# A change to a kernel

A Trainium2 kernel in raw Bass. Each change is traced through the code before it is run; then its result is given, and at the end why.

## The inputs

From the reference program:

~~~python
kernel_name = 'mk_conv_preact_d1_conv_nchw512_abde29'
_drawn_inputs = setup_inputs
def setup_inputs(seed: int = 0):
    np.random.seed(seed)
    _w = jnp.asarray
    def _rec_inputs():
        import jax
        import jax.numpy as jnp
        _gk = jax.random.key(seed)
        x = -8.268e-05 + 0.9999 * jax.random.normal(jax.random.fold_in(_gk, 1), (32, 512, 56, 56), jnp.float32)
        return x
    x = _rec_inputs()
    def _L0_conv_setup():
        import jax, jax.numpy as jnp
        import numpy as np
        B, C, H, W = (32, 512, 56, 56)
        key = jax.random.key(seed)
        k1, k2, k3 = jax.random.split(key, 3)
        x = jax.random.normal(k1, (B, C, H, W), dtype=jnp.float32)
        scale = 1.0 / np.sqrt(C)
        W1 = jax.random.normal(k2, (C, C), dtype=jnp.float32) * scale
        W3 = jax.random.normal(k3, (C, C), dtype=jnp.float32) * scale
        return {'x': x, 'W1': W1, 'W3': W3}
    _L0_conv_all = _L0_conv_setup()
    _L0_conv_in = {k: v for k, v in _L0_conv_all.items() if k in ('W1', 'W3', )}
    del _L0_conv_all
    return {
        "x": x,
        "L0_conv_W1": _L0_conv_in["W1"],
        "L0_conv_W3": _L0_conv_in["W3"],
    }
def setup_inputs(seed=0):
    import zlib
    import numpy as np
    out = dict(_drawn_inputs(seed))
    spreads = {}
    factors = {'L0_conv_W3': 7.162}
    for name, (base, spread) in spreads.items():
        noise = np.random.default_rng([zlib.crc32(name.encode()), seed]).standard_normal(out[name].shape)
        drawn = base * np.exp(spread * noise) if base else spread * noise
        out[name] = jnp.asarray(drawn.astype(out[name].dtype))
    for name, factor in factors.items():
        out[name] = (out[name] * factor).astype(out[name].dtype)
    return out
~~~

## The kernel

This version passes the check below.

~~~python
from contextlib import ExitStack
import concourse.bass as bass
from concourse import mybir
F32 = mybir.dt.float32
FP8 = mybir.dt.float8e4
I32 = mybir.dt.int32
ALU = mybir.AluOpType
ACT = mybir.ActivationFunctionType
AX = mybir.AxisListType
P = 128
GROUPS = 32
GN_EPS = 1e-5
PEAK_MARGIN = 0.5
CONTROL_FLOOR = 1.0
CONTROL_DEFAULT = 1.2
SUBSET = 96
XCHUNK = 448
MEAN_ROW = 512
XR = 3
IN_PLACE = (0, 1)
KEPT_X = (2, 3)
LOAD_ORDER = (2, 0, 1, 3)
RELU_ORDER = (0, 1, 2, 3)
KEEP_ORDER = (0, 1, 2, 3)
class Steps:
    def __init__(self, eng, sem):
        self.eng, self.sem, self.done = eng, sem, 0
    def step(self, ins):
        self.done += 1
        ins.then_inc(self.sem, 1)
    def wait(self, back=0):
        if self.done > back:
            self.eng.wait_ge(self.sem, self.done - back)
def gated_sparsifier(nc, x, w1, w3, out):
    B, C, H, W = x.shape
    HW = H * W
    T = C // P
    HALF = HW // 2
    PER_GROUP = C // GROUPS
    NBLK = -(-HW // P)
    LAST_W = HW - P * (NBLK - 1)
    NT = -(-NBLK // 2)
    NX = HW // XCHUNK
    NM = -(-HW // MEAN_ROW)
    MEAN_COLS = MEAN_ROW // P
    GROUP_T = (0, 3, 6, 9, NT)
    NG = len(GROUP_T) - 1
    GBLK = [min(2 * t, NBLK) for t in GROUP_T]
    GPIX = [min(P * b, HW) for b in GBLK]
    GMAX = max(GPIX[g + 1] - GPIX[g] for g in range(NG))
    SUMS = ((0, 2), (2, 3), (3, 4))
    NS = len(SUMS)
    PIECES = ((0, HALF // 2), (HALF // 2, HALF), (HALF, HW))
    assert T == 4 and NBLK == 25 and LAST_W == 64 and NX * XCHUNK == HW and NM == 7 and GMAX == 832
    x_tiles = x.rearrange("b (t p) h w -> b p t (h w)", p=P)
    out_tiles = out.rearrange("b (t p) h w -> b p t (h w)", p=P)
    with ExitStack() as ctx:
        def sb(name, shape, dt=F32):
            return ctx.enter_context(nc.sbuf_tensor(name, shape, dt))
        def ps(name, shape):
            return ctx.enter_context(nc.psum_tensor(name, shape, F32))
        def sem(name):
            return ctx.enter_context(nc.semaphore(name))
        xs = sb("xs", [P, XR, T, HW])
        rs = sb("rs", [P, 2, len(KEPT_X), HW])
        wt = sb("wt", [P, 2, T, C])
        junk = sb("junk", [P, HW], FP8)
        rows = sb("rows", [P, C])
        control_sb = rows[:, :]
        mean_rows = rows[:, 0:MEAN_ROW]
        ident = sb("ident", [P, P])
        group_avg = sb("group_avg", [P, P])
        group_pick = sb("group_pick", [P, P])
        group_of = sb("group_of", [P, 8])
        row_group = sb("row_group", [P, 8])
        row_tile = sb("row_tile", [P, T])
        sel = sb("sel", [P, T, 32])
        chan_avg = sb("chan_avg", [P, 63])
        row_pick = sb("row_pick", [P, NM])
        row_part = sb("row_part", [P, 2])
        ones = sb("ones", [P, 1])
        half_neg = sb("half_neg", [P, T])
        squares = sb("squares", [P, T + 2])
        row_sum = sb("row_sum", [P, 1])
        row_mean = sb("row_mean", [P, T])
        gst = sb("gst", [P, 2, T])
        gsq = sb("gsq", [P, T])
        gvar = sb("gvar", [P, T])
        geps = sb("geps", [P, T])
        rstd = sb("rstd", [P, T])
        shift = sb("shift", [P, T])
        rsum = sb("rsum", [P, T])
        peak = sb("peak", [P, T])
        margin = sb("margin", [P, T])
        fails = sb("fails", [P, T])
        flag = sb("flag", [1, 1], I32)
        fpeak = sb("fpeak", [P, T])
        fmargin = sb("fmargin", [P, T])
        fkeep = sb("fkeep", [P, T])
        max_and_mean = sb("max_and_mean", [P, NM * MEAN_COLS, 2])
        diff = sb("diff", [P, NBLK])
        absd = sb("absd", [P, NBLK])
        bb = sb("bb", [P, NBLK])
        ymax_parts = sb("ymax_parts", [P, T, NG])
        ymax = sb("ymax", [P, T])
        pooled = sb("pooled", [P, T, NS])
        logits = sb("logits", [P, 2 * T])
        exp_neg = sb("exp_neg", [P, T])
        den = sb("den", [P, T])
        control1 = sb("control1", [P, T])
        c3_high = sb("c3_high", [P, T])
        c3_low = sb("c3_low", [P, T])
        control3 = sb("control3", [P, T])
        control = sb("control", [P, T])
        thres = sb("thres", [P, T])
        ps_turn = ps("ps_turn", [P, 2, 2, 512])
        ps_gate = ps("ps_gate", [P, 2, 1024])
        small0 = ps_gate[:, 0, GMAX:1024]
        small1 = ps_gate[:, 1, GMAX:1024]
        ps_mean_rows = ps_gate[:, 0, 512:512 + MEAN_ROW]
        ps_count = small0[0:1, P:P + 1]
        ps_group = small1[:, 0:2 * T].rearrange("p (a t) -> p a t", t=T)
        ps_logits = small1[:, 8:8 + 2 * T]
        ps_control = ps_logits.rearrange("p (m o) -> p m o", o=T)
        ps_means = small0[:, P + 4:P + 4 + NM * MEAN_COLS].rearrange("p (i j) -> p i j", j=NM)
        mean_in_place = max_and_mean[:, :, :].rearrange("p (j i) c -> p i j c", i=MEAN_COLS)[:, :, :, 1]
        ps_rowsum = ps_gate[:, 1, 0:XCHUNK]
        ps_control_rows = ps_gate[:, 0, 0:C]
        x_loaded = [[[sem(f"x_loaded_{p}_{t}_{h}") for h in range(2)] for t in range(T)] for p in range(XR)]
        x_stored = [[[sem(f"x_stored_{p}_{t}_{h}") for h in range(2)] for t in range(T)] for p in range(XR)]
        x_added = [[[sem(f"x_added_{p}_{t}_{h}") for h in range(2)] for t in range(len(IN_PLACE))]
                   for p in range(XR)]
        w_loaded = [sem("w1_loaded"), sem("w3_loaded")]
        pool_const = sem("pool_const")
        ident_ready = sem("ident_ready")
        const_step = sem("const_step")
        consts_ready = sem("consts_ready")
        w_turned = sem("w_turned")
        wt_ready = sem("wt_ready")
        act_step = sem("act_step")
        dve_step = sem("dve_step")
        pool_step = sem("pool_step")
        mask_step = sem("mask_step")
        sx_summed = sem("sx_summed")
        squared = sem("squared")
        row_mean_ready = sem("row_mean_ready")
        group_sums = sem("group_sums")
        group_copied = sem("group_copied")
        affine_ready = sem("affine_ready")
        relu_done = sem("relu_done")
        fails_ready = sem("fails_ready")
        count_ready = sem("count_ready")
        flag_ready = sem("flag_ready")
        r_final = sem("r_final")
        t_filled = sem("t_filled")
        t_read = sem("t_read")
        mean_rows_mm = sem("mean_rows_mm")
        mean_rows_copied = sem("mean_rows_copied")
        means_mm = sem("means_mm")
        means_ready = sem("means_ready")
        diffed = sem("diffed")
        bb_ready = sem("bb_ready")
        bb_rows = sem("bb_rows")
        gated = sem("gated")
        pooled_ready = sem("pooled_ready")
        control_rows = sem("control_rows")
        control_copied = sem("control_copied")
        logits_mm = sem("logits_mm")
        logits_ready = sem("logits_ready")
        exp_neg_ready = sem("exp_neg_ready")
        kept = sem("kept")
        added = sem("added")
        added_last = sem("added_last")
        def x_tile(s, t):
            return xs[:, s % XR, t, :]
        def r_tile(s, t):
            if t in IN_PLACE:
                return x_tile(s, t)
            return rs[:, s % 2, t - KEPT_X[0], :]
        def half(tile, h):
            return tile[:, HALF * h:HALF * (h + 1)]
        def dram_half(tiles, s, t, h):
            return tiles[s:s + 1, :, t, HALF * h:HALF * (h + 1)].rearrange("b p f -> (b p) f")
        def wait_loaded(eng, s, t):
            for h in range(2):
                eng.wait_ge(x_loaded[s % XR][t][h], 16 * (s // XR + 1))
        def gpix(tile, g, upto=None):
            return tile[:, GPIX[g]:GPIX[g + 1 if upto is None else upto]]
        block = ctx.enter_context(nc.Block())
        @block.sync
        def _(sp):
            def load(s, t, h, src=None):
                if s >= XR:
                    sp.wait_ge(x_stored[s % XR][t][h], 16 * (s // XR))
                sp.dma_start(half(x_tile(s, t), h), dram_half(x_tiles, s if src is None else src, t, h)
                             ).then_inc(x_loaded[s % XR][t][h], 16)
            def store(s, t, h):
                if s == B - 1:
                    sp.wait_ge(added_last, 2 * KEEP_ORDER.index(t) + h + 1)
                elif t in IN_PLACE:
                    sp.wait_ge(x_added[s % XR][t][h], 16 * (s // XR + 1))
                else:
                    sp.wait_ge(added, 4 * s + 2 * (t - KEPT_X[0]) + h + 1)
                sp.dma_start(dram_half(out_tiles, s, t, h), half(x_tile(s, t), h)
                             ).then_inc(x_stored[s % XR][t][h], 16)
            for t in LOAD_ORDER:
                for h in range(2):
                    load(0, t, h)
            for m, w in enumerate((w1, w3)):
                sp.dma_start(rs[:, 1, m, 0:T * C].rearrange("p (k c) -> p k c", k=T),
                             w.rearrange("(k p) c -> p k c", p=P)).then_inc(w_loaded[m], 16)
            for s in range(1, XR):
                for t in LOAD_ORDER:
                    for h in range(2):
                        load(s, t, h)
            for s in range(B - 1):
                nxt = s + XR
                def reload(t, h):
                    if nxt < B:
                        load(nxt, t, h)
                    elif nxt == B and t in IN_PLACE:
                        load(B, t, h, src=B - 1)
                store(s, 2, 0)
                store(s, 0, 0)
                store(s, 0, 1)
                store(s, 2, 1)
                store(s, 1, 0)
                store(s, 1, 1)
                reload(2, 0)
                store(s, 3, 0)
                reload(0, 0)
                reload(0, 1)
                reload(2, 1)
                store(s, 3, 1)
                reload(1, 0)
                reload(1, 1)
                reload(3, 0)
                reload(3, 1)
            for t in KEEP_ORDER:
                for h in range(2):
                    store(B - 1, t, h)
            for p in range(XR):
                for t in range(T):
                    for h in range(2):
                        sp.wait_ge(x_stored[p][t][h], 16 * ((B - 1 - p) // XR + 1))
        @block.tensor
        def _(pe):
            def turn(s, i):
                n = NT * s + i
                if n >= 2:
                    pe.wait_ge(t_read, n - 1)
                for b in range(2 * i, min(2 * i + 2, NBLK)):
                    w = min(P, HW - P * b)
                    for t in range(T):
                        mm = pe.transpose(ps_turn[0:w, n % 2, b - 2 * i, P * t:P * (t + 1)],
                                          r_tile(s, t)[:, P * b:P * b + w], ident[:, :])
                mm.then_inc(t_filled, 1)
            def mean_rows_of(s):
                if s > 0:
                    pe.wait_ge(gated, T * (NG * s - 1))
                for n in range(T * NM):
                    t, j, k = n // NM, n % NM, n % 4
                    w = min(MEAN_ROW, HW - MEAN_ROW * j)
                    mm = pe.matmul(ps_mean_rows[32 * k:32 * k + 32, 0:w], chan_avg[:, 31 - j:63 - j],
                                   r_tile(s, t)[:, MEAN_ROW * j:MEAN_ROW * j + w], start=(n < 4),
                                   stop=(n >= T * NM - 4), skip_group_check=True, tile_position=(0, 32 * k))
                mm.then_inc(mean_rows_mm, 1)
            def turn_means(s):
                pe.wait_ge(mean_rows_copied, s + 1)
                for i in range(MEAN_COLS):
                    mm = pe.matmul(ps_means[:, i, :], mean_rows[:, P * i:P * (i + 1)], row_pick[:, :],
                                   start=True, stop=True)
                mm.then_inc(means_mm, 1)
            def spread(s, g):
                n = NG * s + g
                if n >= 2:
                    pe.wait_ge(gated, T * (n - 1))
                pe.wait_ge(bb_ready, n + 1)
                for b in range(GBLK[g], GBLK[g + 1]):
                    w = min(P, HW - P * b)
                    first = P * (b - GBLK[g])
                    mm = pe.matmul(ps_gate[:, g % 2, first:first + w], bb[0:w, b:b + 1].to_broadcast([w, P]),
                                   ident[0:w, 0:w], start=True, stop=True)
                mm.then_inc(bb_rows, 1)
            def keep_clock(s, n):
                pe.wait_ge(t_read, NT * s + NT - 1)
                for _ in range(n):
                    pe.matmul(ps_turn[:, NT * (s + 1) % 2, 0, :], ident[:, :], wt[:, 0, 0, :], start=True,
                              stop=True, skip_group_check=True)
            def sum_x(s, tiles):
                if s > 1:
                    pe.wait_ge(gated, NG * T * (s - 1))
                for n in tiles:
                    t = LOAD_ORDER[n]
                    wait_loaded(pe, s, t)
                    for c in range(NX):
                        q = NX * n + c
                        k = q % 4
                        mm = pe.matmul(ps_rowsum[32 * k:32 * k + 32, :], sel[:, t, :],
                                       x_tile(s, t)[:, XCHUNK * c:XCHUNK * (c + 1)],
                                       start=(q < 4), stop=(q >= NX * T - 4),
                                       skip_group_check=True, tile_position=(0, 32 * k))
                if n == T - 1:
                    mm.then_inc(sx_summed, 1)
            def group_stats(s):
                pe.wait_ge(row_mean_ready, s + 1)
                if s > 1:
                    pe.wait_ge(logits_ready, s - 1)
                pe.matmul(ps_group[:, 0, :], group_pick[:, :], row_mean[:, :], start=True, stop=True)
                pe.wait_ge(squared, (T + 2) * (s + 1))
                first = LOAD_ORDER[0]
                pe.matmul(ps_group[:, 1, :], group_avg[:, :], squares[:, 0:T], start=True, stop=False,
                          skip_group_check=True)
                for part in range(2):
                    mm = pe.matmul(ps_group[:, 1, first:first + 1], group_avg[:, :],
                                   squares[:, T + part:T + part + 1], start=False, stop=(part == 1),
                                   skip_group_check=True)
                mm.then_inc(group_sums, 1)
            def count_fails(s):
                pe.wait_ge(fails_ready, s + 1)
                for t in range(T):
                    mm = pe.matmul(ps_count, fails[:, t:t + 1], ones[:, :], start=(t == 0), stop=(t == T - 1))
                mm.then_inc(count_ready, 1)
            def control_products(s, products):
                for k in products:
                    pe.wait_ge(pooled_ready, NS * T * s + T * (NS - 1) + k + 1)
                    for m in range(2):
                        first = 32 * (m + 2 * (k % 2))
                        mm = pe.matmul(ps_control_rows[first:first + NS, :], pooled[:, k, :], wt[:, m, k, :],
                                       start=(k < 2), stop=(k >= T - 2), skip_group_check=True,
                                       tile_position=(0, first))
                if k == T - 1:
                    mm.then_inc(control_rows, 1)
            def control_logits(s):
                pe.wait_ge(control_copied, s + 1)
                for o in range(T):
                    mm = pe.matmul(ps_control[:, :, o], control_sb[:, P * o:P * (o + 1)], row_part[:, :],
                                   start=True, stop=True)
                mm.then_inc(logits_mm, 1)
            pe.wait_ge(consts_ready, 1)
            pe.wait_ge(ident_ready, 1)
            sum_x(0, range(T))
            group_stats(0)
            for m in range(2):
                pe.wait_ge(w_loaded[m], 16)
                for k in range(T):
                    n = T * m + k
                    if n >= 4:
                        pe.wait_ge(wt_ready, n - 3)
                    for c in range(T):
                        mm = pe.transpose(ps_turn[:, n // 2 % 2, n % 2, P * c:P * (c + 1)],
                                          rs[:, 1, m, C * c + P * k:C * c + P * (k + 1)], ident[:, :])
                    mm.then_inc(w_turned, 1)
            pe.wait_ge(wt_ready, 2 * T)
            count_fails(0)
            for s in range(B):
                pe.wait_ge(r_final, s + 1)
                turn(s, 0)
                turn(s, 1)
                if s > 0:
                    control_products(s - 1, range(0, 2))
                turn(s, 2)
                if s > 0:
                    control_products(s - 1, range(2, T))
                    control_logits(s - 1)
                mean_rows_of(s)
                if s + 1 < B:
                    sum_x(s + 1, range(0, 2))
                turn_means(s)
                if s + 1 < B:
                    sum_x(s + 1, range(2, T))
                turn(s, 3)
                if s + 1 < B:
                    group_stats(s + 1)
                turn(s, 4)
                spread(s, 0)
                turn(s, 5)
                turn(s, 6)
                turn(s, 7)
                turn(s, 8)
                spread(s, 1)
                turn(s, 9)
                turn(s, 10)
                turn(s, 11)
                turn(s, 12)
                spread(s, 2)
                keep_clock(s, 2)
                spread(s, 3)
                if s + 1 < B:
                    keep_clock(s, 2)
                    count_fails(s + 1)
                    keep_clock(s, 1)
            control_products(B - 1, range(T))
            control_logits(B - 1)
        @block.scalar
        def _(act):
            steps = Steps(act, act_step)
            junk_step = Steps(act, squared)
            def square(s, t, cols, part):
                junk_step.wait()
                junk_step.step(act.activation(junk[:, cols], x_tile(s, t)[:, cols], ACT.Square,
                                              scale=float(HW) ** -0.5, accum_out=squares[:, part:part + 1],
                                              saturate=False))
            def square_piece(s, part):
                t = LOAD_ORDER[0]
                act.wait_ge(x_loaded[s % XR][t][part // 2], 16 * (s // XR + 1))
                square(s, t, slice(*PIECES[part]), T + part if part < 2 else t)
            def square_tile(s, n):
                t = LOAD_ORDER[n]
                wait_loaded(act, s, t)
                square(s, t, slice(0, HW), t)
            def row_means(s):
                act.wait_ge(sx_summed, s + 1)
                junk_step.wait()
                steps.step(act.activation(junk[:, 0:XCHUNK], ps_rowsum, ACT.Identity,
                                          scale=-1.0 / (PER_GROUP * HW), accum_out=row_sum[:, :],
                                          saturate=False))
                steps.wait()
                act.activation(row_mean[:, :], row_tile[:, :], ACT.Identity, scale=row_sum[:, :]
                               ).then_inc(row_mean_ready, 1)
            def copy_group(s):
                act.wait_ge(group_sums, s + 1)
                act.activation(gst[:, :, :], ps_group, ACT.Identity).then_inc(group_copied, 1)
            def relu(s, t):
                act.wait_ge(affine_ready, s + 1)
                if t in KEPT_X and s >= 2:
                    act.wait_ge(added, 4 * (s - 2) + 2 * (t - KEPT_X[0]) + 2)
                act.activation(r_tile(s, t), x_tile(s, t), ACT.Relu, bias=shift[:, t:t + 1],
                               scale=rstd[:, t:t + 1], accum_out=rsum[:, t:t + 1]).then_inc(relu_done, 1)
            def copy_mean_rows(s):
                act.wait_ge(mean_rows_mm, s + 1)
                act.activation(mean_rows[:, :], ps_mean_rows, ACT.Identity).then_inc(mean_rows_copied, 1)
            def copy_means(s):
                act.wait_ge(means_mm, s + 1)
                act.activation(mean_in_place, ps_means, ACT.Identity, scale=-1.0).then_inc(means_ready, 1)
            def gate_values(s, g):
                c = slice(GBLK[g], GBLK[g + 1])
                act.wait_ge(diffed, NG * s + g + 1)
                steps.step(act.activation(absd[:, c], diff[:, c], ACT.Abs))
                steps.wait()
                steps.step(act.activation(absd[:, c], absd[:, c], ACT.Exp, scale=-1.0))
                steps.wait()
                act.activation(bb[:, c], absd[:, c], ACT.Identity, scale=-1.0, bias=ones[:, :]
                               ).then_inc(bb_ready, 1)
            def pool_sum(s, j, t):
                a, b = SUMS[j]
                act.wait_ge(gated, NG * T * s + T * (b - 1) + t + 1)
                y = gpix(r_tile(s, t), a, b)
                act.activation(y, y, ACT.Identity, accum_out=pooled[:, t, j:j + 1]).then_inc(pooled_ready, 1)
            def copy_control(s):
                act.wait_ge(control_rows, s + 1)
                act.activation(control_sb, ps_control_rows, ACT.Identity).then_inc(control_copied, 1)
            def control_exp(s):
                act.wait_ge(logits_ready, s + 1)
                act.activation(exp_neg[:, :], logits[:, 0:T], ACT.Exp, scale=-1.0).then_inc(exp_neg_ready, 1)
            act.wait_ge(consts_ready, 1)
            for part in range(3):
                square_piece(0, part)
            for n in range(1, T):
                square_tile(0, n)
            row_means(0)
            copy_group(0)
            act.wait_ge(wt_ready, 2 * T)
            for t in RELU_ORDER:
                relu(0, t)
            for s in range(B):
                has_next = s + 1 < B
                if has_next:
                    square_piece(s + 1, 0)
                if s > 0:
                    copy_control(s - 1)
                if has_next:
                    square_piece(s + 1, 1)
                if s > 0:
                    control_exp(s - 1)
                if has_next:
                    square_piece(s + 1, 2)
                    square_tile(s + 1, 1)
                    square_tile(s + 1, 2)
                copy_mean_rows(s)
                if has_next:
                    square_tile(s + 1, 3)
                copy_means(s)
                if has_next:
                    row_means(s + 1)
                gate_values(s, 0)
                if has_next:
                    copy_group(s + 1)
                    relu(s + 1, RELU_ORDER[0])
                gate_values(s, 1)
                if has_next:
                    relu(s + 1, RELU_ORDER[1])
                    relu(s + 1, RELU_ORDER[2])
                gate_values(s, 2)
                for t in range(3):
                    pool_sum(s, 0, t)
                gate_values(s, 3)
                if has_next:
                    relu(s + 1, RELU_ORDER[3])
                pool_sum(s, 0, 3)
                for j in range(1, NS):
                    for t in range(T):
                        pool_sum(s, j, t)
            copy_control(B - 1)
            control_exp(B - 1)
        @block.vector
        def _(dve):
            MASK_STEPS = 4
            steps = Steps(dve, dve_step)
            consts = Steps(dve, const_step)
            dve.memset(chan_avg[:, :], 0.0)
            dve.memset(ones[:, :], 1.0)
            dve.memset(max_and_mean[:, :, :], 0.0)
            dve.memset(ps_gate[:, 0, :], 0.0)
            dve.memset(half_neg[:, :], -0.5)
            consts.step(dve.memset(sel[:, :, :], 0.0))
            consts.wait()
            dve.memset(chan_avg[:, 31:32], 1.0 / C)
            dve.wait_ge(ident_ready, 1)
            dve.tensor_reduce(row_tile[:, :], ident[:, :].rearrange("p (k t g) -> p t k g", k=4, t=T), AX.XY,
                              ALU.add)
            dve.tensor_reduce(row_part[:, :], ident[:, :].rearrange("p (a m r) -> p m a r", a=2, m=2)[:, :, :, 0:NS],
                              AX.XY, ALU.add)
            dve.tensor_reduce(row_pick[:, :], ident[:, :].rearrange("p (k r) -> p r k", k=4)[:, 0:NM, :], AX.X,
                              ALU.add)
            dve.tensor_reduce(row_group[:, :], ident[:, :].rearrange("p (a g) -> p g a", g=8), AX.X, ALU.add)
            consts.step(dve.tensor_reduce(group_of[:, :], ident[:, :].rearrange("p (g c) -> p g c", g=8), AX.X,
                                          ALU.add))
            consts.wait()
            for t in range(T):
                dve.tensor_copy(sel[:, t, 8 * t:8 * (t + 1)], group_of[:, :])
            for g in range(8):
                dve.tensor_copy(group_pick[:, PER_GROUP * g:PER_GROUP * (g + 1)],
                                row_group[:, g:g + 1].to_broadcast([P, PER_GROUP]))
                ins = dve.tensor_scalar(group_avg[:, PER_GROUP * g:PER_GROUP * (g + 1)],
                                        group_of[:, g:g + 1].to_broadcast([P, PER_GROUP]), 1.0 / PER_GROUP, None,
                                        ALU.mult)
            ins.then_inc(consts_ready, 1)
            for n in range(2 * T):
                dve.wait_ge(w_turned, n + 1)
                dve.tensor_scalar(wt[:, n // T, n % T, :], ps_turn[:, n // 2 % 2, n % 2, :], 1.0 / HW, None,
                                  ALU.mult).then_inc(wt_ready, 1)
            def peaks(s):
                dve.wait_ge(relu_done, T * (s + 1))
                a, b = IN_PLACE[0], KEPT_X[0]
                dve.tensor_reduce(peak[:, a:b], xs[:, s % XR, a:b, 0:SUBSET], AX.X, ALU.max)
                steps.step(dve.tensor_reduce(peak[:, b:T], rs[:, s % 2, :, 0:SUBSET], AX.X, ALU.max))
            def margins(s):
                steps.wait()
                steps.step(dve.scalar_tensor_tensor(margin[:, :], rsum[:, :], -1.0 / HW, peak[:, :],
                                                    ALU.mult, ALU.add))
            def find_fails(s):
                steps.wait()
                dve.tensor_scalar(fails[:, :], margin[:, :], PEAK_MARGIN, None, ALU.is_lt
                                  ).then_inc(fails_ready, 1)
            def read_count(s):
                dve.wait_ge(count_ready, s + 1)
                dve.tensor_copy(flag[:, :], ps_count).then_inc(flag_ready, 1)
            def mask_channels(s):
                masks = Steps(dve, mask_step)
                masks.done = MASK_STEPS * s
                for t in range(T):
                    ins = dve.tensor_reduce(fpeak[:, t:t + 1], r_tile(s, t), AX.X, ALU.max)
                masks.step(ins)
                masks.wait()
                masks.step(dve.scalar_tensor_tensor(fmargin[:, :], rsum[:, :], -1.0 / HW, fpeak[:, :],
                                                    ALU.mult, ALU.add))
                masks.wait()
                masks.step(dve.tensor_scalar(fkeep[:, :], fmargin[:, :], PEAK_MARGIN, None, ALU.is_ge))
                masks.wait()
                for t in range(T):
                    ins = dve.tensor_scalar(r_tile(s, t), r_tile(s, t), fkeep[:, t:t + 1], None, ALU.mult)
                masks.step(ins)
                masks.wait()
                dve.sem_inc(r_final, 1)
                assert masks.done == MASK_STEPS * (s + 1)
            def settle_channels(s):
                dve.wait_ge(flag_ready, s + 1)
                open_channels = dve.value_load(flag[0:1, 0:1], min_val=0, max_val=C)
                with dve.If(open_channels > 0):
                    mask_channels(s)
                with dve.Else():
                    dve.sem_inc(mask_step, MASK_STEPS)
                    dve.sem_inc(r_final, 1)
            def block_max(s, i):
                n = NT * s + i
                dve.wait_ge(t_filled, n + 1)
                if i < NT - 1:
                    ins = dve.tensor_reduce(max_and_mean[:, 2 * i:2 * i + 2, 0], ps_turn[:, n % 2, :, :], AX.X, ALU.max)
                else:
                    ins = dve.tensor_reduce(max_and_mean[0:LAST_W, 2 * i:2 * i + 1, 0], ps_turn[0:LAST_W, n % 2, 0:1, :],
                                            AX.X, ALU.max)
                ins.then_inc(t_read, 1)
            def differ(s, g):
                c = slice(GBLK[g], GBLK[g + 1])
                dve.wait_ge(t_read, NT * s + GROUP_T[g + 1])
                dve.wait_ge(means_ready, s + 1)
                dve.tensor_reduce(diff[:, c], max_and_mean[:, c, :], AX.X, ALU.add).then_inc(diffed, 1)
            def gate(s, g, t):
                if t == 0:
                    dve.wait_ge(bb_rows, NG * s + g + 1)
                y = gpix(r_tile(s, t), g)
                n = GPIX[g + 1] - GPIX[g]
                dve.tensor_tensor_reduce(out=y, in0=y, in1=ps_gate[:, g % 2, 0:n], scale=1.0, scalar=0.0,
                                         op0=ALU.mult, op1=ALU.max, accum_out=ymax_parts[:, t, g:g + 1]
                                         ).then_inc(gated, 1)
            def top(s):
                dve.wait_ge(gated, NG * T * (s + 1))
                steps.step(dve.tensor_reduce(ymax[:, :], ymax_parts[:, :, :], AX.X, ALU.max))
            def control_sums(s):
                dve.wait_ge(logits_mm, s + 1)
                dve.tensor_copy(logits[:, :], ps_logits).then_inc(logits_ready, 1)
                dve.wait_ge(logits_ready, s + 1)
                dve.scalar_tensor_tensor(c3_high[:, :], logits[:, T:2 * T], CONTROL_FLOOR,
                                         logits[:, T:2 * T], ALU.is_ge, ALU.mult)
                steps.step(dve.tensor_scalar(c3_low[:, :], logits[:, T:2 * T], CONTROL_FLOOR, CONTROL_DEFAULT,
                                             ALU.is_lt, ALU.mult))
            def threshold(s):
                steps.wait()
                steps.step(dve.tensor_tensor(control3[:, :], c3_high[:, :], c3_low[:, :], ALU.add))
                dve.wait_ge(exp_neg_ready, s + 1)
                steps.step(dve.tensor_scalar(den[:, :], exp_neg[:, :], 1.0, None, ALU.add))
                steps.wait(back=1)
                steps.step(dve.tensor_tensor(control[:, :], control3[:, :], ymax[:, :], ALU.mult))
                steps.wait(back=1)
                steps.step(dve.reciprocal(control1[:, :], den[:, :]))
                steps.wait()
                steps.step(dve.tensor_tensor(thres[:, :], control[:, :], control1[:, :], ALU.mult))
            def keep_tile(s, t):
                r = r_tile(s, t)
                dve.scalar_tensor_tensor(r, r, thres[:, t:t + 1], r, ALU.is_ge, ALU.mult).then_inc(kept, 1)
            peaks(0)
            margins(0)
            find_fails(0)
            read_count(0)
            settle_channels(0)
            for s in range(B):
                block_max(s, 0)
                block_max(s, 1)
                block_max(s, 2)
                if s > 0:
                    control_sums(s - 1)
                    threshold(s - 1)
                if s > 0:
                    steps.wait()
                    for t in KEEP_ORDER[0:3]:
                        keep_tile(s - 1, t)
                differ(s, 0)
                if s > 0:
                    keep_tile(s - 1, KEEP_ORDER[3])
                for i in range(3, 6):
                    block_max(s, i)
                differ(s, 1)
                for i in range(3):
                    block_max(s, 6 + i)
                    gate(s, 0, i)
                gate(s, 0, 3)
                differ(s, 2)
                for i in range(4):
                    block_max(s, 9 + i)
                    gate(s, 1, i)
                differ(s, 3)
                nxt = s + 1
                for t in range(T):
                    gate(s, 2, t)
                if nxt < B:
                    peaks(nxt)
                    margins(nxt)
                    find_fails(nxt)
                gate(s, 3, 0)
                if nxt < B:
                    read_count(nxt)
                    settle_channels(nxt)
                for t in range(1, T):
                    gate(s, 3, t)
                top(s)
            last = B - 1
            control_sums(last)
            threshold(last)
            steps.wait()
            for n, t in enumerate(KEEP_ORDER):
                keep_tile(last, t)
                if t in IN_PLACE:
                    wait_loaded(dve, B, t)
                    other = x_tile(B, t)
                else:
                    other = r_tile(last, t)
                dve.wait_ge(kept, T * last + n + 1)
                for h in range(2):
                    o = half(x_tile(last, t), h)
                    dve.tensor_tensor(o, o, half(other, h), ALU.add).then_inc(added_last, 1)
        @block.gpsimd
        def _(pool):
            steps = Steps(pool, pool_step)
            pool.memset(ident[:, :], 0.0).then_inc(pool_const, 1)
            pool.wait_ge(pool_const, 1)
            pool.affine_select(out=ident[:, :], in_=ident[:, :], compare_op=ALU.not_equal, fill=1.0, base=0,
                               pattern=[[-1, P]], channel_multiplier=1).then_inc(ident_ready, 1)
            pool.wait_ge(consts_ready, 1)
            def affine(s):
                pool.wait_ge(group_copied, s + 1)
                steps.step(pool.tensor_tensor(gsq[:, :], gst[:, 0, :], gst[:, 0, :], ALU.mult))
                steps.wait()
                steps.step(pool.tensor_tensor(gvar[:, :], gst[:, 1, :], gsq[:, :], ALU.subtract))
                steps.wait()
                steps.step(pool.tensor_scalar(geps[:, :], gvar[:, :], 0.0, GN_EPS, ALU.max, ALU.add))
                steps.wait()
                steps.step(pool.tensor_tensor(rstd[:, :], geps[:, :], half_neg[:, :], ALU.pow))
                steps.wait()
                pool.tensor_tensor(shift[:, :], gst[:, 0, :], rstd[:, :], ALU.mult).then_inc(affine_ready, 1)
            affine(0)
            for s in range(B):
                if s > 0:
                    for t in IN_PLACE:
                        pool.wait_ge(kept, T * (s - 1) + KEEP_ORDER.index(t) + 1)
                        for h in range(2):
                            pool.dma_start(half(x_tile(s - 1, t), h), dram_half(x_tiles, s - 1, t, h),
                                           accum_op=ALU.add).then_inc(x_added[(s - 1) % XR][t][h], 16)
                if s + 1 < B:
                    affine(s + 1)
                if s > 0:
                    pool.wait_ge(kept, T * s)
                    for t in KEPT_X:
                        for h in range(2):
                            o = half(x_tile(s - 1, t), h)
                            pool.tensor_tensor(o, o, half(r_tile(s - 1, t), h), ALU.add).then_inc(added, 1)
_INS = ["x", "L0_conv_W1", "L0_conv_W3"]
def kernel(**inputs):
    import numpy as np
    import concourse.bacc as bacc
    from concourse.bass_utils import run_bass_kernel_spmd
    nc = bacc.Bacc("TRN2", target_bir_lowering=False, num_devices=1, dynamic_dma_scratch_size=1024)
    arrays, args = {}, []
    for name in _INS:
        a = np.ascontiguousarray(inputs[name])
        arrays[f"in_{name}"] = a
        args.append(nc.dram_tensor(f"in_{name}", a.shape, mybir.dt.from_np(a.dtype), kind="ExternalInput").ap())
    shape = inputs["x"].shape
    args.append(nc.dram_tensor("out_0", shape, F32, kind="ExternalOutput").ap())
    gated_sparsifier(nc, *args)
    r = run_bass_kernel_spmd(nc, [arrays], core_ids=[0])
    return r.results[0]["out_0"]
~~~

## The check

Each version is built for the chip and then run in the instruction-level simulator with its race detector on. The run must end, and the outputs must be finite and agree with the reference within bounds. A version can fail by a data race, a semaphore race, a deadlock, NaN or inf, wrong values, a read of memory that it has not written, or a refusal by the build. The simulator fills memory that was never written with NaN and refuses most reads of bytes that still belong to an earlier tile.

## Change 1, to the kernel above

~~~diff
--- before.py
+++ after.py
@@ -89,6 +89,8 @@
         geps = sb("geps", [P, T])
         rstd = sb("rstd", [P, T])
         shift = sb("shift", [P, T])
+        tile_sum = sb("tile_sum", [P, T])
+        warm = sb("warm", [P, 1])
         rsum = sb("rsum", [P, T])
         peak = sb("peak", [P, T])
         margin = sb("margin", [P, T])
@@ -126,6 +128,7 @@
         mean_in_place = max_and_mean[:, :, :].rearrange("p (j i) c -> p i j c", i=MEAN_COLS)[:, :, :, 1]
         ps_rowsum = ps_gate[:, 1, 0:XCHUNK]
         ps_control_rows = ps_gate[:, 0, 0:C]
+        ps_tile_sums = [ps_turn[:, n // 2, n % 2, 0:XCHUNK] for n in range(T)]
         x_loaded = [[[sem(f"x_loaded_{p}_{t}_{h}") for h in range(2)] for t in range(T)] for p in range(XR)]
         x_stored = [[[sem(f"x_stored_{p}_{t}_{h}") for h in range(2)] for t in range(T)] for p in range(XR)]
         x_added = [[[sem(f"x_added_{p}_{t}_{h}") for h in range(2)] for t in range(len(IN_PLACE))]
@@ -142,6 +145,13 @@
         pool_step = sem("pool_step")
         mask_step = sem("mask_step")
         sx_summed = sem("sx_summed")
+        first_tile_summed = sem("first_tile_summed")
+        first_sum_ready = sem("first_sum_ready")
+        first_mean_ready = sem("first_mean_ready")
+        first_group_sums = sem("first_group_sums")
+        first_group_copied = sem("first_group_copied")
+        first_affine_ready = sem("first_affine_ready")
+        x_in_out = [[sem(f"x_in_out_{t}_{h}") for h in range(2)] for t in range(len(IN_PLACE))]
         squared = sem("squared")
         row_mean_ready = sem("row_mean_ready")
         group_sums = sem("group_sums")
@@ -189,14 +199,14 @@
         block = ctx.enter_context(nc.Block())
         @block.sync
         def _(sp):
-            def load(s, t, h, src=None):
+            def load(s, t, h):
                 if s >= XR:
                     sp.wait_ge(x_stored[s % XR][t][h], 16 * (s // XR))
-                sp.dma_start(half(x_tile(s, t), h), dram_half(x_tiles, s if src is None else src, t, h)
+                sp.dma_start(half(x_tile(s, t), h), dram_half(x_tiles, s, t, h)
                              ).then_inc(x_loaded[s % XR][t][h], 16)
             def store(s, t, h):
                 if s == B - 1:
-                    sp.wait_ge(added_last, 2 * KEEP_ORDER.index(t) + h + 1)
+                    sp.wait_ge(added_last, 2 * (t - KEPT_X[0]) + h + 1)
                 elif t in IN_PLACE:
                     sp.wait_ge(x_added[s % XR][t][h], 16 * (s // XR + 1))
                 else:
@@ -219,7 +229,8 @@
                     if nxt < B:
                         load(nxt, t, h)
                     elif nxt == B and t in IN_PLACE:
-                        load(B, t, h, src=B - 1)
+                        sp.dma_start(dram_half(out_tiles, B - 1, t, h), dram_half(x_tiles, B - 1, t, h)
+                                     ).then_inc(x_in_out[t][h], 16)
                 store(s, 2, 0)
                 store(s, 0, 0)
                 store(s, 0, 1)
@@ -236,7 +247,7 @@
                 reload(1, 1)
                 reload(3, 0)
                 reload(3, 1)
-            for t in KEEP_ORDER:
+            for t in KEPT_X:
                 for h in range(2):
                     store(B - 1, t, h)
             for p in range(XR):
@@ -302,8 +313,29 @@
                                        skip_group_check=True, tile_position=(0, 32 * k))
                 if n == T - 1:
                     mm.then_inc(sx_summed, 1)
+            def first_tile_sum(n):
+                t = LOAD_ORDER[n]
+                wait_loaded(pe, 0, t)
+                for c in range(NX):
+                    k = c % 4
+                    mm = pe.matmul(ps_tile_sums[n][32 * k:32 * k + 32, :], sel[:, t, :],
+                                   x_tile(0, t)[:, XCHUNK * c:XCHUNK * (c + 1)], start=(c < 4), stop=(c >= NX - 4),
+                                   skip_group_check=True, tile_position=(0, 32 * k))
+                mm.then_inc(first_tile_summed, 1)
+            def first_group_stats(n):
+                t = LOAD_ORDER[n]
+                pe.wait_ge(first_mean_ready, n + 1)
+                pe.matmul(ps_group[:, 0, t:t + 1], group_pick[:, :], row_mean[:, t:t + 1], start=True, stop=True)
+                pe.wait_ge(squared, n + 3)
+                mm = pe.matmul(ps_group[:, 1, t:t + 1], group_avg[:, :], squares[:, t:t + 1], start=True,
+                               stop=(n > 0), skip_group_check=True)
+                if n == 0:
+                    for part in range(2):
+                        mm = pe.matmul(ps_group[:, 1, t:t + 1], group_avg[:, :], squares[:, T + part:T + part + 1],
+                                       start=False, stop=(part == 1), skip_group_check=True)
+                mm.then_inc(first_group_sums, 1)
             def group_stats(s):
-                pe.wait_ge(row_mean_ready, s + 1)
+                pe.wait_ge(row_mean_ready, s)
                 if s > 1:
                     pe.wait_ge(logits_ready, s - 1)
                 pe.matmul(ps_group[:, 0, :], group_pick[:, :], row_mean[:, :], start=True, stop=True)
@@ -339,13 +371,18 @@
                 mm.then_inc(logits_mm, 1)
             pe.wait_ge(consts_ready, 1)
             pe.wait_ge(ident_ready, 1)
-            sum_x(0, range(T))
-            group_stats(0)
+            first_tile_sum(0)
+            for n in range(1, T):
+                first_tile_sum(n)
+                first_group_stats(n - 1)
+            first_group_stats(T - 1)
             for m in range(2):
                 pe.wait_ge(w_loaded[m], 16)
                 for k in range(T):
                     n = T * m + k
-                    if n >= 4:
+                    if n < 4:
+                        pe.wait_ge(first_sum_ready, n + 1)
+                    else:
                         pe.wait_ge(wt_ready, n - 3)
                     for c in range(T):
                         mm = pe.transpose(ps_turn[:, n // 2 % 2, n % 2, P * c:P * (c + 1)],
@@ -390,6 +427,8 @@
                     keep_clock(s, 2)
                     count_fails(s + 1)
                     keep_clock(s, 1)
+                else:
+                    keep_clock(s, 6)
             control_products(B - 1, range(T))
             control_logits(B - 1)
         @block.scalar
@@ -410,7 +449,7 @@
                 wait_loaded(act, s, t)
                 square(s, t, slice(0, HW), t)
             def row_means(s):
-                act.wait_ge(sx_summed, s + 1)
+                act.wait_ge(sx_summed, s)
                 junk_step.wait()
                 steps.step(act.activation(junk[:, 0:XCHUNK], ps_rowsum, ACT.Identity,
                                           scale=-1.0 / (PER_GROUP * HW), accum_out=row_sum[:, :],
@@ -419,10 +458,15 @@
                 act.activation(row_mean[:, :], row_tile[:, :], ACT.Identity, scale=row_sum[:, :]
                                ).then_inc(row_mean_ready, 1)
             def copy_group(s):
-                act.wait_ge(group_sums, s + 1)
+                act.wait_ge(group_sums, s)
                 act.activation(gst[:, :, :], ps_group, ACT.Identity).then_inc(group_copied, 1)
             def relu(s, t):
-                act.wait_ge(affine_ready, s + 1)
+                if s == 0:
+                    act.wait_ge(first_affine_ready, LOAD_ORDER.index(t) + 1)
+                else:
+                    act.wait_ge(affine_ready, s)
+                if t in KEPT_X and s == 1:
+                    act.wait_ge(w_turned, 2 * T)
                 if t in KEPT_X and s >= 2:
                     act.wait_ge(added, 4 * (s - 2) + 2 * (t - KEPT_X[0]) + 2)
                 act.activation(r_tile(s, t), x_tile(s, t), ACT.Relu, bias=shift[:, t:t + 1],
@@ -453,16 +497,18 @@
             def control_exp(s):
                 act.wait_ge(logits_ready, s + 1)
                 act.activation(exp_neg[:, :], logits[:, 0:T], ACT.Exp, scale=-1.0).then_inc(exp_neg_ready, 1)
+            act.wait_ge(ident_ready, 1)
+            act.activation(warm[:, :], ident[:, 0:1], ACT.Square)
             act.wait_ge(consts_ready, 1)
             for part in range(3):
                 square_piece(0, part)
-            for n in range(1, T):
-                square_tile(0, n)
-            row_means(0)
-            copy_group(0)
-            act.wait_ge(wt_ready, 2 * T)
-            for t in RELU_ORDER:
-                relu(0, t)
+            square_tile(0, 1)
+            relu(0, LOAD_ORDER[0])
+            square_tile(0, 2)
+            relu(0, LOAD_ORDER[1])
+            square_tile(0, 3)
+            relu(0, LOAD_ORDER[2])
+            relu(0, LOAD_ORDER[3])
             for s in range(B):
                 has_next = s + 1 < B
                 if has_next:
@@ -508,6 +554,17 @@
             MASK_STEPS = 4
             steps = Steps(dve, dve_step)
             consts = Steps(dve, const_step)
+            def first_mean(n):
+                t = LOAD_ORDER[n]
+                dve.wait_ge(first_tile_summed, n + 1)
+                dve.tensor_reduce(tile_sum[:, n:n + 1], ps_tile_sums[n], AX.X, ALU.add).then_inc(first_sum_ready, 1)
+                dve.wait_ge(first_sum_ready, n + 1)
+                dve.tensor_scalar(row_mean[:, t:t + 1], tile_sum[:, n:n + 1], -1.0 / (PER_GROUP * HW), None, ALU.mult
+                                  ).then_inc(first_mean_ready, 1)
+            def first_group_copy(n):
+                t = LOAD_ORDER[n]
+                dve.wait_ge(first_group_sums, n + 1)
+                dve.tensor_copy(gst[:, :, t:t + 1], ps_group[:, :, t:t + 1]).then_inc(first_group_copied, 1)
             dve.memset(chan_avg[:, :], 0.0)
             dve.memset(ones[:, :], 1.0)
             dve.memset(max_and_mean[:, :, :], 0.0)
@@ -536,6 +593,11 @@
                                         group_of[:, g:g + 1].to_broadcast([P, PER_GROUP]), 1.0 / PER_GROUP, None,
                                         ALU.mult)
             ins.then_inc(consts_ready, 1)
+            first_mean(0)
+            for n in range(1, T):
+                first_mean(n)
+                first_group_copy(n - 1)
+            first_group_copy(T - 1)
             for n in range(2 * T):
                 dve.wait_ge(w_turned, n + 1)
                 dve.tensor_scalar(wt[:, n // T, n % T, :], ps_turn[:, n // 2 % 2, n % 2, :], 1.0 / HW, None,
@@ -678,17 +740,14 @@
             control_sums(last)
             threshold(last)
             steps.wait()
-            for n, t in enumerate(KEEP_ORDER):
+            for t in IN_PLACE:
                 keep_tile(last, t)
-                if t in IN_PLACE:
-                    wait_loaded(dve, B, t)
-                    other = x_tile(B, t)
-                else:
-                    other = r_tile(last, t)
-                dve.wait_ge(kept, T * last + n + 1)
+            for t in KEPT_X:
+                keep_tile(last, t)
+                dve.wait_ge(kept, T * last + t + 1)
                 for h in range(2):
                     o = half(x_tile(last, t), h)
-                    dve.tensor_tensor(o, o, half(other, h), ALU.add).then_inc(added_last, 1)
+                    dve.tensor_tensor(o, o, half(r_tile(last, t), h), ALU.add).then_inc(added_last, 1)
         @block.gpsimd
         def _(pool):
             steps = Steps(pool, pool_step)
@@ -697,8 +756,21 @@
             pool.affine_select(out=ident[:, :], in_=ident[:, :], compare_op=ALU.not_equal, fill=1.0, base=0,
                                pattern=[[-1, P]], channel_multiplier=1).then_inc(ident_ready, 1)
             pool.wait_ge(consts_ready, 1)
+            def first_affine(n):
+                t = LOAD_ORDER[n]
+                c = slice(t, t + 1)
+                pool.wait_ge(first_group_copied, n + 1)
+                steps.step(pool.tensor_tensor(gsq[:, c], gst[:, 0, c], gst[:, 0, c], ALU.mult))
+                steps.wait()
+                steps.step(pool.tensor_tensor(gvar[:, c], gst[:, 1, c], gsq[:, c], ALU.subtract))
+                steps.wait()
+                steps.step(pool.tensor_scalar(geps[:, c], gvar[:, c], 0.0, GN_EPS, ALU.max, ALU.add))
+                steps.wait()
+                steps.step(pool.tensor_tensor(rstd[:, c], geps[:, c], half_neg[:, c], ALU.pow))
+                steps.wait()
+                pool.tensor_tensor(shift[:, c], gst[:, 0, c], rstd[:, c], ALU.mult).then_inc(first_affine_ready, 1)
             def affine(s):
-                pool.wait_ge(group_copied, s + 1)
+                pool.wait_ge(group_copied, s)
                 steps.step(pool.tensor_tensor(gsq[:, :], gst[:, 0, :], gst[:, 0, :], ALU.mult))
                 steps.wait()
                 steps.step(pool.tensor_tensor(gvar[:, :], gst[:, 1, :], gsq[:, :], ALU.subtract))
@@ -708,7 +780,8 @@
                 steps.step(pool.tensor_tensor(rstd[:, :], geps[:, :], half_neg[:, :], ALU.pow))
                 steps.wait()
                 pool.tensor_tensor(shift[:, :], gst[:, 0, :], rstd[:, :], ALU.mult).then_inc(affine_ready, 1)
-            affine(0)
+            for n in range(T):
+                first_affine(n)
             for s in range(B):
                 if s > 0:
                     for t in IN_PLACE:
@@ -724,6 +797,12 @@
                         for h in range(2):
                             o = half(x_tile(s - 1, t), h)
                             pool.tensor_tensor(o, o, half(r_tile(s - 1, t), h), ALU.add).then_inc(added, 1)
+            for t in IN_PLACE:
+                pool.wait_ge(kept, T * (B - 1) + t + 1)
+                for h in range(2):
+                    pool.wait_ge(x_in_out[t][h], 16)
+                    pool.dma_start(dram_half(out_tiles, B - 1, t, h), half(x_tile(B - 1, t), h),
+                                   accum_op=ALU.add).then_inc(x_stored[(B - 1) % XR][t][h], 16)
 _INS = ["x", "L0_conv_W1", "L0_conv_W3"]
 def kernel(**inputs):
     import numpy as np
~~~

### Trace

1. Diff by hunk.
 - New SBUF `tile_sum` and `warm`. New view `ps_tile_sums`, one per `ps_turn` bank. New `first_*` and `x_in_out` semaphores.
 - Sync: `load` loses `src`. The x of the last sample goes DRAM to DRAM into `out`. Only `KEPT_X` is stored at the end.
 - Tensor: `first_tile_sum` and `first_group_stats` replace `sum_x(0)` and `group_stats(0)`. The weight turns n<4 get a wait on `first_sum_ready`. `keep_clock(s, 6)` is added at the end.
 - Scalar: counts shift from s+1 to s, `relu(0, t)` is interleaved, a warm activation is added and the `wt_ready` wait is dropped.
 - Vector: `first_mean`, `first_group_copy` and a new tail.
 - Pool: `first_affine` per tile, and a final accumulate DMA into `out`.

2. Space. `xs` is 150528 bytes, `rs` 50176, `wt` 16384, `junk` 3136, `rows` 2048, and `ident`/`group_avg`/`group_pick` 1536: 223808. The small tensors total about 2000 bytes, and `tile_sum` and `warm` add 20. The sum is near 225.9 KB against 229376 less 1024 of scratch. Even with padding of small tensors to 32 bytes it fits. Ten new semaphores leave the count below the 256 on the core, of which some are reserved.

3. Do the tile sums fit their banks? `ps_turn[:, n // 2, n % 2, 0:448]` is 1792 bytes in bank n. `start=(c < 4)` clears quadrant k once each, and c=4,5,6 add to k=0,1,2. `sel[:, t, :]` puts the sums in rows 8t..8t+7 of each quadrant and zeros elsewhere, so row masking by `row_tile` is not needed. `row_mean[:, t]` with `group_pick` gives the same mean as before.

4. Weight turns over the same banks. Turn n<4 writes bank n after `first_sum_ready >= n+1`, incremented by the reduce that read bank n. For n=4 it waits `wt_ready >= 1`. No reader is left.

5. `rs[:, 1]` holds the raw weights. With the `wt_ready` wait gone, does a relu overwrite them? `relu(0, t)` writes `rs[:, 0]`; `relu(1, t)` for kept tiles waits `w_turned >= 8`. Closed there.

6. Squares. Part counts 1..3 cover the first tile, then 4, 5, 6. Stats n waits `n + 3`: 3, 4, 5, 6. At n=0 `squares[:, 2]` comes from part 2 and the other parts from columns 4 and 5. In-place `relu(0, 0)` overwrites x only after `first_affine_ready >= 2`, which descends from `first_tile_summed >= 2` and `squared >= 4`. Both readers are done.

7. Counts of the old chain. `sx_summed` is first incremented for s=1 and `row_means(1)` waits 1; `row_mean_ready`, `group_sums`, `group_copied` and `affine_ready` shift likewise. `copy_group(1)` overwrites `gst` after ACT passed `first_affine_ready >= 4`, so Pool's reads are finished. `affine(1)` rewrites `rstd` after `group_copied >= 1`, which follows `relu(0, ·)` on ACT.

8. PSUM bank map. `ps_turn` fills four banks, and `ps_gate[:, 1, 512:1024]` is one 2 KiB bank, the last. `small1` begins at column 832, so all of `ps_group`, both rows and every t, lies in that one bank. The matmuls and the copies both cover all four quadrants.

9. Does PE write that bank while DVE reads it? PE order: sum 0, sum 1, stats 0, sum 2, stats 1, sum 3, stats 2, stats 3. DVE order: mean 0, mean 1, copy 0, mean 2, copy 1, mean 3, copy 2, copy 3.
 Stats 1 waits `first_mean_ready >= 2` and `squared >= 4`. Mean 1 precedes copy 0 on DVE, so neither wait covers copy 0. Copy 0 only waits `first_group_sums >= 1`. Nothing orders `ps_group[:, 0, 0:1]` written by stats 1 after `ps_group[:, :, 2:3]` read by copy 0.

10. The last trip is tighter. Stats 2 and stats 3 are adjacent on PE. Stats 3's first matmul waits `first_mean_ready >= 4`, set by mean 3. The next DVE instruction is copy 2, whose wait `first_group_sums >= 3` is likely already met, since behind sum 3 on PE stats 2 needs only mean 2 and `squared >= 5` while mean 3 still needs reduce and scale. The end of mean 3 then releases both the write by stats 3 and the read by copy 2. The columns differ (3 against 1), yet the bank and the quadrants are the same. The Trainium skill's page on PSUM says that two engines on one bank × quadrant at once raise `PSUM_COLLISION` whatever the addresses, and that guarding must be by bank.

11. Does the rest of the code guard by bank? `group_stats(s)` waits `logits_ready >= s - 1` before writing `ps_group`, columns 0..7, while the logits occupy columns 8..15 of `small1`. The addresses are disjoint, so that wait protects the bank. The new path has no counterpart naming `first_group_copied` on PE; only Pool waits on it.

12. Accumulation itself. In stats n the `start=True` into row 1 is followed directly by `start=False` into the same column, with no clearing between. Finished columns keep their data, because only bits are cleared. Values would be right.

13. The tail. With B=32, s=29 issues the copies of x into `out`, counted by `x_in_out`. Pool waits `kept >= 125` and 126, then `x_in_out >= 16`, then accumulates from SBUF; an accumulating DMA from GpSimd is legal. `x_stored[1][t][h]` gets ten Sync stores (s=1..28) plus this one: 176 = 16*((31-1)//3+1). The load of sample 31 waits 160, and the Pool increment depends on that load through `kept`, so it cannot meet it early. `added_last` reaches 4 and the stores wait 1..4.

14. `keep_clock(31, 6)` writes slot 13*32 % 2 = 0 after `t_read >= 415`; the last turn is n=415 in slot 1. The slot has been read. Warm reads `ident` after `ident_ready`. No cyclic wait appears in the new prologue: mean n+1 needs only sum n+1, which PE issues before stats n.

15. Weighing. The dependency counts, values, space and tail hold. The fault is the unordered pair on the `ps_group` bank: `first_group_stats(n + 1)` against `first_group_copy(n)`, most exposed at n=2 where one semaphore event frees both. The forecast is a PSUM bank conflict reported as a race. The residual doubt is whether the detector judges disjoint columns in one bank by that rule.

Verdict before the run: it fails with a data race (chance of passing: 33 in 100).

### Result

The version failed with a data race.

~~~text
PsumBankConflict: PSUM bank conflict (core 0): PE WRITE(ps_gate) and the earlier DVE READ(ps_gate) both use PSUM bank 7, partitions 0-31, and nothing orders them: the earlier instruction is DVE instruction #37 and engine PE is only synchronized with DVE instructions through #36.
Prior Instruction I-12365 : DVE TensorCopy wait:S[first_group_sums]>=1 out=[dt.float32@gst_set+2:[[8, 128], [4, 2]]] in=[dt.float32@ps_gate_set+1858:[[2048, 128], [4, 2]]]  update:S[first_group_copied]++1
Current Instruction I-1112 :  PE Matmult wait:S[first_mean_ready]>=2 out=[dt.float32@ps_gate_set+1856:[[2048, 128], [1, 1]]] in=[dt.float32@row_mean_set:[[4, 128], [1, 1]], dt.float32@group_pick_set:[[128, 128], [1, 128]]] start_tensor_calc=True stop_tensor_calc=True tile_size=(128, 128) tile_position=(0, 0) 
~~~

## Trying a fix

Steps 9 and 10 found this fault: PE's wait first_mean_ready>=2 covers DVE only through #36, while copy 0 is DVE #37. Both touch bank 7. Stats n needs first_group_copied>=n before its first matmul, which covers every adjacent pair.

~~~diff
--- before.py
+++ after.py
@@ -326,4 +326,6 @@
                 t = LOAD_ORDER[n]
                 pe.wait_ge(first_mean_ready, n + 1)
+                if n > 0:
+                    pe.wait_ge(first_group_copied, n)
                 pe.matmul(ps_group[:, 0, t:t + 1], group_pick[:, :], row_mean[:, t:t + 1], start=True, stop=True)
                 pe.wait_ge(squared, n + 3)
~~~

Every matmul of stats 1, 2 and 3 now follows the preceding copy's read of bank 7. No cycle arises: copy n-1 stands behind mean n on DVE, which needs sum n, and PE issues sum n before stats n-1. After stats 3, the weight turns and wt_ready order copy 3 before later writes. No space or semaphore is added. The remaining risk is a hidden fault, chiefly in the DRAM accumulate tail, whose counts hold when recounted. Chance of passing: 88 in 100.

The patched version stopped with an error in the simulator.

~~~text
RuntimeError: Attempt to update semaphore #132 x_stored_1_0_0 in software dma but it must start at 0 and instead its value is 160
~~~

### A second try, on top of the first

The bank conflict is gone, and a fault of the tail that it hid now shows. The message names x_stored_1_0_0: a software DMA's semaphore must start at 0, but it holds 160. Sync's stores of samples 1, 4, ..., 28 gave it ten increments of 16. Pool's closing accumulate, `then_inc(x_stored[(B - 1) % XR][t][h], 16)`, is its first software DMA. The Trainium skill's DMA page likewise asks for a dedicated semaphore that is 0 at first use. All four closing DMAs make this slip. `x_added[1][t][h]` serves: Pool's software DMAs alone increment it, starting from 0, and it reaches 160 before sample 31. Sync must then wait for 176 there at the end; `load(31, t, h)` already waited for the 160 of `x_stored`.

~~~diff
--- before.py
+++ after.py
@@ -254,5 +254,6 @@
                 for t in range(T):
                     for h in range(2):
-                        sp.wait_ge(x_stored[p][t][h], 16 * ((B - 1 - p) // XR + 1))
+                        ends = x_added if p == (B - 1) % XR and t in IN_PLACE else x_stored
+                        sp.wait_ge(ends[p][t][h], 16 * ((B - 1 - p) // XR + 1))
         @block.tensor
         def _(pe):
@@ -805,5 +806,5 @@
                     pool.wait_ge(x_in_out[t][h], 16)
                     pool.dma_start(dram_half(out_tiles, B - 1, t, h), half(x_tile(B - 1, t), h),
-                                   accum_op=ALU.add).then_inc(x_stored[(B - 1) % XR][t][h], 16)
+                                   accum_op=ALU.add).then_inc(x_added[(B - 1) % XR][t][h], 16)
 _INS = ["x", "L0_conv_W1", "L0_conv_W3"]
 def kernel(**inputs):
~~~

Each closing accumulate becomes the eleventh software DMA on its x_added semaphore, so the start at 0 holds and the final count is 16 * 11 = 176. The store of sample 28 waits for 160, and sample 31's increment follows it through the reload and kept, so no semaphore race appears. No semaphore is added. The remaining risk is a fault in the final DRAM accumulation or its values, since the earlier run stopped before it. Chance of passing: 90 in 100.

The patched version passed the check.

The run confirms that both faults are gone and that the closing accumulates end with right values; the patched version was not run on a chip. The patch cures them. It gives up the overlap of stats n with copy n-1 on the `ps_group` bank. The wait on `first_group_copied` was also run without the `x_added` lines, and got past the conflict; the two `x_added` lines were tested only together.

## Why change 1 failed

The rule for the first fault is in the Trainium skill's PSUM page: two engines on one bank and quadrant must be ordered, whatever the addresses. In the passing kernel `group_stats(0)` wrote all columns before it raised `group_sums`, and `copy_group(0)` followed on that semaphore, so no later start-up write met that read.

The second fault has a rule of its own. The page on DMA asks for a dedicated semaphore that is 0 at its first DMA use, and the simulator enforces it for a software DMA. A correct total is not enough when another queue has already raised the semaphore. Before the change, Pool's DMAs incremented only `x_added`, and the last sample was added on DVE and stored by Sync, so `x_stored` belonged to Sync alone.

A chip is exposed to the first fault too. If the two accesses overlap, the PSUM page gives `PSUM_COLLISION`, and the reader mostly gets wrong data. Whether they overlap in a given execution is not run. What a chip does with the shared `x_stored` semaphore is not run either.

The trace in hindsight. The forecast was right. Step 9 decided it and names the reported pair exactly. Step 10 adds the pair at n = 3, a real second instance of the same gap that the same wait closes. The result settles step 15's doubt: the checker does judge disjoint columns of one bank as a conflict. Step 12 is too general: only stats 0 follows its `start=True` into row 1 with `start=False` matmuls, under `if n == 0`. Its conclusion on the values is not affected.

Step 13 counted the `x_stored` increments correctly, 16 * 11 = 176, but passed the tail without asking whose DMAs had raised the semaphore. Step 15 then took the tail to hold. The run after the first try stopped there, so the count was right and the tail still failed. The patched version keeps Pool's increments on `x_added` and passed.

To carry over. When one batch of PSUM results is split into per-tile writes and reads by two engines in the same bank and quadrants, check that waits order each matmul against each copy, even if the columns differ; here the next matmul had to wait for the previous tile's copy. A wait on an earlier instruction of the reading engine does not cover the copy issued after it. When a software DMA takes over a completion count, check also that its semaphore is still 0 when the first software DMA on it is issued; a right total does not show that.
